# A change to a kernel

A Trainium2 kernel in raw Bass. Each change is traced through the code before it is run; then its result is given, and at the end why.

## The inputs

From the reference program:

~~~python
kernel_name = 'mk_gnn_ffn_d2_gnn_r8_5cd007'
~~~

The reference program's inputs, by name, type and shape:

~~~text
x: float32 [1250, 1024]
src: int32 [20000]
dst: int32 [20000]
edge_weight: float32 [20000]
L0_gnn_bias: float32 [1024]
L0_ffn_router_w: float32 [1024, 8]
L0_ffn_router_b: float32 [8]
L0_ffn_w1: float32 [8, 1024, 1024]
L0_ffn_b1: float32 [8, 1024]
L0_ffn_w2: float32 [8, 512, 1024]
L0_ffn_b2: float32 [8, 1024]
L1_gnn_rms_w: float32 [1024]
L1_gnn_W_down: float32 [1024, 256]
L1_gnn_Wl: float32 [256, 256]
L1_gnn_Wr: float32 [256, 256]
L1_gnn_att: float32 [4, 64]
L1_gnn_W_up: float32 [256, 1024]
L1_ffn_w_gate: float32 [352, 1024]
L1_ffn_w_up: float32 [352, 1024]
L1_ffn_w_down: float32 [1024, 352]
~~~

## The kernel

This version passes the check below. Parts that the changes do not touch are left out, as marked.

~~~python
from contextlib import ExitStack
import concourse.bass as bass
from concourse import mybir
F32 = mybir.dt.float32
F16 = mybir.dt.float16
BF16 = mybir.dt.bfloat16
I32 = mybir.dt.int32
ALU = mybir.AluOpType
ACT = mybir.ActivationFunctionType
AX = mybir.AxisListType
P = 128
N = 1250
D = 1024
E = 20000
KT = D // P
NT = -(-N // P)
LAST = N - (NT - 1) * P
HALF = 512
EP = 125
EJ = E // EP
SLOTS = 4
# ... lines 22 to 24 left out
XE = 8
HID = 512
XS = (N + XE * (P - 1)) // P
# ... lines 28 to 32 left out
FF = 352
# ... lines 34 to 38 left out
def after(engine, sem, value):
    if not isinstance(value, int) or value > 0:
        engine.wait_ge(sem, value)
# ... lines 42 to 46 left out
class Link:
    def __init__(self, engine, sem):
        self.engine, self.sem, self.count = engine, sem, 0
    def __call__(self, instruction):
        self.count += 1
        instruction.then_inc(self.sem, 1)
        self.engine.wait_ge(self.sem, self.count)
def pools(nc, ctx):
    def sb(name, shape, dt=F32):
        return ctx.enter_context(nc.sbuf_tensor(name, shape, dt))
# ... lines 57 to 59 left out
    def sem(name):
        held.append(nc.alloc_semaphore(name))
        return held[-1]
# ... lines 63 to 68 left out
def build_constants(nc, c, src, dst, weight, x, raw):
    with ExitStack() as ctx:
        sb, ps, sem = pools(nc, ctx)
# ... lines 72 to 76 left out
        block = ctx.enter_context(nc.Block())
        @block.gpsimd
        def _(pool):
            nc.gpsimd.iota(c.iota[:], pattern=[[1, D]], base=0, channel_multiplier=0,
                           allow_small_or_imprecise_dtypes=True).then_inc(iotas, 1)
            nc.gpsimd.iota(c.part[:], pattern=[[1, 1]], base=0, channel_multiplier=1,
                           allow_small_or_imprecise_dtypes=True).then_inc(iotas, 1)
        @block.vector
        def _(dve):
            link = Link(dve, step)
            nc.vector.memset(c.x[:, NT - 1, :], 0.0).then_inc(tail_zeroed, 1)
            nc.vector.memset(c.ones[:], 1.0)
            dve.wait_ge(iotas, 2)
            nc.vector.tensor_scalar(c.before[:], c.iota[:, 0:P], c.part[:, 0:1], None, ALU.is_gt)
            link(nc.vector.tensor_scalar(c.ident[:], c.iota[:, 0:P], c.part[:, 0:1], None, ALU.is_equal))
            nc.vector.tensor_scalar(c.big_ident[:], spread(c.ident[:], 1, NH), BIG, None, ALU.mult)
            nc.vector.tensor_copy(c.ident_b[:], c.ident[:])
            link(nc.vector.tensor_copy(row_number_i[:], c.part[0:3 * GH, :]))
            link(nc.vector.tensor_scalar(row_number_i[:], row_number_i[:], GH - 1, None, ALU.bitwise_and))
            link(nc.vector.tensor_copy(row_number[:], row_number_i[:]))
            nc.vector.tensor_scalar(c.row_select[:], spread(c.iota[0:3 * GH, 0:GH], 2, P), row_number[:, 0:1], None, ALU.is_equal)
        @block.sync
        def _(sp):
            sp.dma_start(raw.dst[:], dst.rearrange("(p j) -> p j", p=EP)).then_inc(raw.loaded, 16)
            sp.dma_start(raw.src[:], src.rearrange("(p j) -> p j", p=EP)).then_inc(raw.loaded, 16)
            sp.dma_start(raw.weight[:], weight.rearrange("(p j) -> p j", p=EP)).then_inc(raw.loaded, 16)
            for t in range(NT - 1):
                sp.dma_start(c.x[:, t, :], x[t * P:(t + 1) * P, :]).then_inc(raw.x_loaded, 16)
            sp.wait_ge(tail_zeroed, 1)
            sp.dma_start(c.x[0:LAST, NT - 1, :], x[(NT - 1) * P:N, :]).then_inc(raw.x_loaded, 16)
# ... lines 107 to 132 left out
def sorting_memory(sb, ps, sem, c, name, rows, classes, width, slots):
# ... lines 134 to 140 left out
    k.units_end = sb(name + "_units_end", [P, classes])
# ... lines 142 to 157 left out
def build_weights(nc, c, mix):
    PAIR = 2
    with ExitStack() as ctx:
        sb, ps, sem = pools(nc, ctx)
        part = sb("weight_part", [P, 3, NS])
# ... lines 163 to 172 left out
        block = ctx.enter_context(nc.Block())
        @block.gpsimd
        def _(pool):
            nc.gpsimd.memset(mix[:], 0.0).then_inc(cleared, 1)
        @block.vector
        def _(dve):
# ... lines 179 to 210 left out
        def _(pe):
            def multiply(g, j):
                pe.wait_ge(one_hots, g + 1)
                after(pe, added, g - 1)
                for half in range(2):
                    cols = slice(half * HALF, (half + 1) * HALF)
                    for k in range(SLOTS):
                        for q in range(3):
                            ins = pe.matmul(product[:, j, cols], target[:, j, k, q, :], source[:, j, k, cols],
                                            start=(k == 0 and q == 0), stop=(k == SLOTS - 1 and q == 2))
                ins.then_inc(products, 1)
            multiply(0, 0)
            multiply(1, 1)
            with pe.Fori(1, NG // PAIR) as i:
                for j in range(PAIR):
                    multiply(i * PAIR + j, j)
def pipeline(engine, count, stages, unroll=2):
# ... lines 228 to 233 left out
    end = begin + rounds * unroll
# ... lines 235 to 247 left out
class Normaliser:
    def __init__(self, name, nc, c, sb, ps, sem, keep=None, second_eps=None, all_turned=None):
        self.nc, self.c, self.keep, self.second_eps, self.all_turned = nc, c, keep, second_eps, all_turned
        self.stats = sb(name + "_stats", [P, 2, 2, 6])
        self.moments = sb(name + "_moments", [P, 2, 2])
# ... lines 253 to 262 left out
        self.turned_ps = ps(name + "_normal_turned_ps", [P, 2, KT // 2, P])
# ... lines 264 to 276 left out
    def vector(self, dve, t, j, moments=True, rows=True, quantised=None):
        nc, x = self.nc, self.c.x
        if moments:
# ... lines 280 to 283 left out
            dve.sem_inc(self.stats_awaited, 1)
            nc.vector.bn_aggr(self.moments[:, j, :], self.stats[:, j, :, :]).then_inc(self.moments_ready, 1)
# ... lines 286 to 315 left out
    def tensor(self, pe, t, j):
        pe.wait_ge(self.normal_ready, t + 1)
        for half in range(2):
            after(pe, self.taken, 2 * t + half - 1)
            for k in range(KT // 2):
                b = half * (KT // 2) + k
                cols = slice(b * P, (b + 1) * P)
# ... lines 323 to 325 left out
    def scalar(self, act, t, j):
        for half in range(2):
# ... lines 328 to 334 left out
            self.nc.scalar.copy(target, self.turned_ps[:, half, :, :]).then_inc(self.taken, 1)
def prepare(nc, c, raw, edge_rows, token_rows, q_gate, q_up, q_down, in_rows, down_rows, mixing):
    FB = -(-FF // P)
# ... lines 338 to 341 left out
    with ExitStack() as ctx:
        sb, ps, sem = pools(nc, ctx)
# ... lines 344 to 348 left out
        low = sb("low", [EP, EJ], I32)
        address = sb("address", [EP, EJ], I32)
# ... lines 351 to 361 left out
        norm = Normaliser("mixing", nc, c, sb, ps, sem, all_turned=mixing)
# ... lines 363 to 368 left out
        staged = sb("weight_staged", [P, 2, KT, P])
        turned_ps = ps("weight_turned_ps", [P, 2, 2, KT // 2, P])
# ... lines 371 to 375 left out
        block = ctx.enter_context(nc.Block())
        @block.sync
        def _(sp):
            for n, (w, b, rows) in enumerate(wide_tiles):
                after(sp, wide.done, n - 1)
                sp.dma_start(raw_wide[0:rows, n % 2, :], (q_gate, q_up)[w][b * P:b * P + rows, :]).then_inc(wide_here[n % 2], 16)
            for n in range(THIN):
                after(sp, thin.done, n - 1)
                sp.dma_start(raw_thin[:, n % 2, :], q_down[n * P:(n + 1) * P, :]).then_inc(thin_here[n % 2], 16)
            sp.wait_ge(sorted_rows, 16 * EJ)
            sp.dma_start(c.edges[:].rearrange("p s k -> p (s k)"),
                         edge_rows.rearrange("(p s) k -> p (s k)", p=P)).then_inc(reloaded, 16)
            sp.wait_ge(reloaded, 16)
            sp.wait_ge(tokens_filled, 16 * XS)
        @block.tensor
        def _(pe):
            count_totals(nc, pe, c, k, EP, NT)
            for n in range(WIDE + THIN):
                after(pe, taken, n - 1)
                if n < WIDE:
                    rows = wide_tiles[n][2]
                    pe.wait_ge(wide.done, n + 1)
                    for b in range(KT):
                        ins = pe.transpose(turned_ps[:, n % 2, b // 4, b % 4, 0:rows], level[0:rows, n % 2, b * P:(b + 1) * P],
                                           c.ident[0:rows, 0:rows])
                else:
                    pe.wait_ge(thin.done, n - WIDE + 1)
                    for b in range(FB):
                        cols = min(P, FF - b * P)
                        ins = pe.transpose(turned_ps[0:cols, n % 2, 0, b, :], level_thin[:, n % 2, b * P:b * P + cols], c.ident[:])
# ... lines 406 to 411 left out
        def _(act):
            act.wait_ge(zeros_ready, 1)
            for s in range(XS):
                act.dma_start(token_rows[s * P:(s + 1) * P, :], zeros[:]).then_inc(tokens_filled, 16)
            for n in range(WIDE + THIN):
                act.wait_ge(turned, n + 1)
                after(act, stored[n % 2], stores_before(n))
                if n < WIDE:
                    w, b, rows = wide_tiles[n]
                    nc.scalar.copy(staged[:, n % 2, :, 0:rows],
                                   turned_ps[:, n % 2, :, :, 0:rows].rearrange("p h k r -> p (h k) r")).then_inc(taken, 1)
                    act.wait_ge(taken, n + 1)
                    first = w * FF + b * P
                    act.dma_start(in_rows[:, :, first:first + rows], staged[:, n % 2, :, 0:rows]).then_inc(stored[n % 2], 16)
                else:
                    for b in range(FB):
                        rows = min(P, FF - b * P)
                        ins = nc.scalar.copy(staged[0:rows, n % 2, b, :], turned_ps[0:rows, n % 2, 0, b, :])
# ... lines 430 to 440 left out
        def _(dve):
# ... lines 442 to 446 left out
            dve.wait_ge(raw.loaded, 48)
# ... lines 448 to 454 left out
            link(nc.vector.tensor_copy(row[:, :, 2], raw.weight[:]))
# ... lines 456 to 462 left out
            for n in range(WIDE + THIN):
# ... lines 464 to 476 left out
                if n < NT:
                    norm.vector(dve, n, n % 2, moments=False)
        @block.gpsimd
        def _(pool):
            nc.gpsimd.memset(norm.power[:], -0.5).then_inc(norm.power_ready, 1)
            pool.wait_ge(empty_ready, 1)
            pool.dma_start(edge_rows.rearrange("(p s) k -> p (s k)", p=P),
                           empty_edges[:].rearrange("p s k -> p (s k)")).then_inc(edges_filled, 16)
            pool.wait_ge(edges_filled, 16)
            pool.wait_ge(norm.power_ready, 1)
            pool.wait_ge(number_ready, 1)
            for j in range(EJ):
                pool.indirect_dma_start(out=edge_rows, out_offset=bass.IndirectOffsetOnAxis(ap=address[:, j:j + 1], axis=0),
                                        in_=row[:, j, :], in_offset=None).then_inc(sorted_rows, 16)
                if j % BETWEEN == BETWEEN - 1 and j // BETWEEN < NT:
                    norm.gpsimd(pool, j // BETWEEN, j // BETWEEN % 2)
def mix_and_route(nc, c, mix, mixing, bias, router_w, router_b, token_rows):
    STEPS = 5
    with ExitStack() as ctx:
        sb, ps, sem = pools(nc, ctx)
# ... lines 497 to 499 left out
        norm = Normaliser("routing", nc, c, sb, ps, sem, keep=normal)
        weight = sb("router_weight", [P, KT, XE])
        router_bias = sb("router_bias", [P, XE])
        order = sb("expert_order", [P, XE])
        valid = sb("valid", [P, 1])
        logit = sb("logit", [P, 2, XE])
        best = sb("best", [P, 2, 1])
        first = sb("first", [P, 2, XE])
        member = sb("token_member", [P, XE, NT])
        logit_ps = ps("logit_product", [P, XE])
        k = sorting_memory(sb, ps, sem, c, "token", P, XE, NT, XS)
# ... lines 511 to 514 left out
        loaded = sem("router_loaded")
# ... lines 516 to 519 left out
        block = ctx.enter_context(nc.Block())
        @block.sync
        def _(sp):
            sp.dma_start(bias_rows[:], bias.partition_broadcast(P)).then_inc(bias_loaded, 16)
            sp.dma_start(weight[:], router_w.rearrange("(k p) e -> p k e", p=P)).then_inc(loaded, 16)
            sp.dma_start(router_bias[:], router_b.partition_broadcast(P)).then_inc(loaded, 16)
        @block.gpsimd
        def _(pool):
            nc.gpsimd.memset(norm.power[:], -0.5).then_inc(norm.power_ready, 1)
            pool.wait_ge(norm.power_ready, 1)
            pool.wait_ge(bias_loaded, 16)
            def add_bias(t, j, r):
                tile = c.x[:, bass.ds(t, 1), :]
                nc.gpsimd.tensor_tensor(tile, tile, spread(bias_rows[:], 1, 1), ALU.add).then_inc(biased, 1)
            pipeline(pool, NT, [(2, add_bias), (0, lambda t, j, r: norm.gpsimd(pool, t, j))])
            pool.wait_ge(placed, 1)
            for t in range(NT):
                rows = P if t < NT - 1 else LAST
                pool.indirect_dma_start(out=token_rows, out_offset=bass.IndirectOffsetOnAxis(ap=c.token_place[0:rows, t:t + 1], axis=0),
                                        in_=normal[0:rows, t, :], in_offset=None).then_inc(sent, 16)
            pool.wait_ge(sent, 16 * NT)
        @block.scalar
        def _(act):
            pipeline(act, NT, [(0, lambda t, j, r: norm.scalar(act, t, j))])
        @block.tensor
        def _(pe):
            def multiply(t):
                after(pe, summed, t - 1)
                for half in range(2):
                    cols = slice(half * HALF, (half + 1) * HALF)
                    for b in range(KT):
                        ins = pe.matmul(mixed_ps[:, t % 2, cols], mixing[:, t, b, :], mix[:, b, cols],
                                        start=(b == 0), stop=(b == KT - 1))
                ins.then_inc(mixed, 1)
            def score(t):
                pe.wait_ge(norm.taken, 2 * t + 2)
                after(pe, chosen, STEPS * (t - 1) + 1)
                for b in range(KT):
                    ins = pe.matmul(logit_ps[:], norm.turned_sb[:, t % 2, b, :], weight[:, b, :],
                                    start=(b == 0), stop=(b == KT - 1))
                ins.then_inc(norm.products, 1)
            for t in range(NT + 2):
                if t < NT:
                    multiply(t)
                if t == 0:
                    pe.wait_ge(loaded, 32)
# ... lines 566 to 568 left out
            count_totals(nc, pe, c, k, P, XE)
        @block.vector
        def _(dve):
            link = Link(dve, step)
            link(nc.vector.memset(k.all_one[:], 1.0))
            link(nc.vector.tensor_scalar(order[:], c.iota[:, 0:XE], -1.0, float(XE), ALU.mult, ALU.add))
            link(nc.vector.tensor_scalar(valid[:], c.part[:], float(LAST), None, ALU.is_lt))
            dve.wait_ge(loaded, 32)
            def add_mixed(t, j, r):
                dve.wait_ge(biased, t + 1)
                dve.wait_ge(mixed, t + 1)
                tile = c.x[:, bass.ds(t, 1), :]
                nc.vector.tensor_tensor(tile, tile, mixed_ps[:, j:j + 1, :], ALU.add).then_inc(summed, 1)
                dve.wait_ge(summed, t + 1)
                dve.sem_inc(norm.stats_awaited, 1)
                norm.vector(dve, t, j, rows=False)
            def choose(t, j, r):
                pick = Link(dve, chosen)
                pick.count = t * STEPS
                dve.wait_ge(norm.products, t + 1)
                pick(nc.vector.tensor_tensor(logit[:, j, :], logit_ps[:], router_bias[:], ALU.add))
                pick(nc.vector.tensor_reduce(best[:, j, :], logit[:, j, :], AX.X, ALU.max))
                pick(nc.vector.scalar_tensor_tensor(first[:, j, :], logit[:, j, :], best[:, j, :], order[:], ALU.is_ge, ALU.mult))
                pick(nc.vector.tensor_reduce(best[:, j, :], first[:, j, :], AX.X, ALU.max))
                pick(nc.vector.tensor_scalar(member[:, :, bass.ds(t, 1)], spread(order[:], 2, 1), best[:, j, :], None, ALU.is_equal))
# ... lines 594 to 599 stand in the diff
    with ExitStack() as ctx:
        sb, ps, sem = pools(nc, ctx)
        weight1 = sb("expert_weight1", [P, 2, KT, 2 * HID])
        weight2 = sb("expert_weight2", [P, 2, HB, D])
        bias1 = sb("expert_bias1", [1, 2, 2 * HID])
        bias2 = sb("expert_bias2", [1, 2, D])
        token = sb("slot_token", [P, 2, D])
        token_turned = sb("token_turned", [P, 2, KT, P])
        gate = sb("expert_gate", [P, 2, HID])
        hidden = sb("expert_hidden", [P, 2, HID])
        hidden_turned = sb("hidden_turned", [P, 2, HB, P])
        result = sb("expert_result", [P, 2, D])
        turned_ps = ps("token_turned_ps", [P, KT // 2, P])
        hidden_ps = ps("hidden_ps", [P, 2, 2 * HID])
# ... lines 614 to 707 stand in the diff
        def _(dve):
            def multiply(s, j, r):
                dve.wait_ge(gates, s + 1)
                after(dve, hiddens_turned, s - 1)
# ... lines 712 to 720 stand in the diff
        sb, ps, sem = pools(nc, ctx)
        norm = Normaliser("projecting", nc, c, sb, ps, sem, second_eps=1e-6)
        down = sb("down_weight", [P, KT, HD])
        scale = sb("rms_weight", [P, KT])
        sides = sb("side_weights", [P, HB, 2 * HD])
        gathered = sb("expert_gathered", [P, 2, D])
        narrow = sb("narrow_turned", [P, 2, HB, P])
        score = sb("self_score", [P, 2, HD])
        right_rest = sb("right_rest", [P, 1, HD])
        narrow_ps = ps("narrow_ps", [P, 2, HB, HALF // 2])
        sides_ps = ps("sides_ps", [P, 2, HALF])
        loaded = sem("projection_loaded")
# ... lines 733 to 742 left out
        block = ctx.enter_context(nc.Block())
        @block.sync
        def _(sp):
            sp.dma_start(scale[:], rms_w.rearrange("(k p) -> p k", p=P), allow_slow_non_contiguous=True).then_inc(loaded, 16)
            sp.dma_start(down[:], w_down.rearrange("(k p) f -> p k f", p=P)).then_inc(loaded, 16)
            sp.dma_start(sides[:, :, 0:HD], w_l.rearrange("(k p) f -> p k f", p=P)).then_inc(loaded, 16)
            sp.dma_start(sides[:, :, HD:2 * HD], w_r.rearrange("(k p) f -> p k f", p=P)).then_inc(loaded, 16)
            sp.dma_start(c.att_rows[:], att.rearrange("h d -> (h d)").partition_broadcast(P)).then_inc(loaded, 16)
            for t in range(NT):
                sp.wait_ge(sides_taken, t + 1)
                sp.dma_start(left_rows[t * P:(t + 1) * P, :], both[:, t, 0:HD]).then_inc(stored, 16)
            sp.wait_ge(stored, 16 * NT)
        @block.gpsimd
        def _(pool):
            nc.gpsimd.memset(norm.power[:], -0.5).then_inc(norm.power_ready, 1)
            nc.gpsimd.memset(norm.second[:], norm.second_eps).then_inc(norm.power_ready, 1)
            pool.wait_ge(norm.power_ready, 2)
            for t in range(NT + 1):
                if t < NT:
                    after(pool, updated, t - 1)
                    pool.indirect_dma_start(out=gathered[:, t % 2, :], out_offset=None, in_=expert_rows,
                                            in_offset=bass.IndirectOffsetOnAxis(ap=c.token_place[:, t:t + 1], axis=0)
                                            ).then_inc(rows_here[t % 2], 16)
                if t >= 1:
                    norm.gpsimd(pool, t - 1, (t - 1) % 2)
        @block.vector
        def _(dve):
            dve.wait_ge(loaded, 80)
            for k in range(KT):
                ins = nc.vector.tensor_scalar(down[:, k, :], down[:, k, :], scale[:, k:k + 1], None, ALU.mult)
            ins.then_inc(scaled, 1)
            def update(t, j, r):
                dve.wait_ge(rows_here[j], r * 16 + 16)
                tile = c.x[:, bass.ds(t, 1), :]
                nc.vector.tensor_tensor(tile, tile, gathered[:, j:j + 1, :], ALU.add).then_inc(updated, 1)
                dve.wait_ge(updated, t + 1)
                dve.sem_inc(update_awaited, 1)
                norm.vector(dve, t, j)
            def take(t, j, r):
                dve.wait_ge(sided, t + 1)
                nc.vector.tensor_scalar(both[:, bass.ds(t, 1), :], sides_ps[:, j:j + 1, :], 1.0, None, ALU.mult).then_inc(sides_taken, 1)
                dve.wait_ge(sides_taken, t + 1)
                step = Link(dve, parted)
                step.count = 5 * t
                rest = right_rest[:]
                for q in range(3):
                    part = right_parts[:, bass.ds(t, 1), q * HD:(q + 1) * HD]
                    source = both[:, bass.ds(t, 1), HD:2 * HD] if q == 0 else rest
# ... lines 791 to 793 left out
            pipeline(dve, NT, [(1, update), (0, take)])
# ... lines 795 to 804 left out
        def _(act):
            def take_narrow(t, j, r):
                act.wait_ge(norm.products, t + 1)
                after(act, sided, t - 1)
                nc.scalar.copy(narrow[:, j, :, :], narrow_ps[:, j, :, 0:P]).then_inc(narrow_taken, 1)
            pipeline(act, NT, [(1, lambda t, j, r: norm.scalar(act, t, j)), (0, take_narrow)])
        @block.tensor
        def _(pe):
            pe.wait_ge(scaled, 1)
            def narrow_down(t, j, r):
                pe.wait_ge(norm.taken, 2 * t + 2)
                after(pe, narrow_taken, t - 1)
                for m in range(HB):
                    for k in range(KT):
                        ins = pe.matmul(narrow_ps[:, j, m, 0:P], down[:, k, m * P:(m + 1) * P], norm.turned_sb[:, j, k, :],
                                        start=(k == 0), stop=(k == KT - 1))
# ... lines 821 to 827 left out
            pipeline(pe, NT, [(1, lambda t, j, r: norm.tensor(pe, t, j)), (0, narrow_down), (0, make_sides)])
def attend(nc, c, left_rows, both, right_parts, best, total):
    B, B3, B2 = 6, 3, 2
    with ExitStack() as ctx:
        sb, ps, sem = pools(nc, ctx)
        index = sb("gather_index", [P, B, SLOTS], I32)
# ... lines 834 to 854 left out
        turned_ps = ps("member_turned_ps", [P, SLOTS, 2 * P], BF16)
# ... lines 856 to 871 left out
        S.rows = sem("score_rows_ready")
# ... lines 873 to 885 left out
        block = ctx.enter_context(nc.Block())
        @block.gpsimd
        def _(pool):
            def gather(g, j, r):
                after(pool, S.values, g - B + 1)
                nc.gpsimd.tensor_copy(index[:, j, :], c.source_i[:, bass.ds(g * SLOTS, SLOTS)]).then_inc(S.indexed, 1)
                pool.wait_ge(S.indexed, g + 1)
                pool.sem_inc(S.index_awaited, 1)
                for k in range(SLOTS):
                    pool.indirect_dma_start(out=left[:, j, k, :], out_offset=None, in_=left_rows,
                                            in_offset=bass.IndirectOffsetOnAxis(ap=index[:, j, k:k + 1], axis=0)
# ... lines 897 to 901 left out
            pipeline(pool, NG, [(3, gather), (0, weigh)], unroll=B)
        @block.vector
        def _(dve):
            tile_of = {}
            def load_tile(use):
                def work(g, j, r):
                    tile_of[use] = dve.value_load(c.group_tile[0:1, bass.ds(g, 1)], min_val=0, max_val=NT - 1)
                return work
            def max_of_slot(k):
                def work(g, j, r):
                    dve.wait_ge(S.spread, SLOTS * g + k + 1)
                    nc.vector.tensor_reduce(slot_best[:, j, :, k], spread_ps[:, k % 2, :, :], AX.X, ALU.max
                                            ).then_inc(S.slot_maxed, 1)
                return work
# ... lines 916 to 920 left out
            def raise_best(n):
                def work(g, j, r):
# ... lines 923 to 927 left out
                    if n in (1, 2, 8):
                        mine = best[:, bass.ds(tile_of["best"], 1), :]
# ... lines 930 to 948 left out
                return work
            def accumulate(g, j, r):
# ... lines 951 to 954 left out
                for h in range(NH):
                    mine = total[:, bass.ds(tile, 1), h, :]
# ... lines 957 to 959 left out
            def prepare(g, j, r):
# ... lines 961 to 963 left out
                for k in range(SLOTS):
                    nc.vector.tensor_scalar(member[:, j, k, :], c.iota[:, 0:P], c.edges[:, bass.ds(g * SLOTS + k, 1), 1],
# ... lines 966 to 973 left out
            def score_edges(n):
                def work(g, j, r):
# ... lines 976 to 994 left out
                return work
            pipeline(dve, NG, [(0, max_of_slot(0)), (3, load_tile("right")), (0, max_of_slot(1)), (3, prepare),
# ... lines 997 to 1004 left out
        def _(act):
# ... lines 1006 to 1016 left out
            def take_member(g, j, r):
                act.wait_ge(S.turned, g + 1)
                after(act, S.best_edges, g - B + 1)
                nc.scalar.activation(member_turned[:, j, :, :], turned_ps[:, :, 0:P], ACT.Copy, bias=1.0
                                     ).then_inc(S.turned_taken, 1)
            def leave_members(g, j, r):
                act.wait_ge(S.members, g + 1)
                after(act, S.spread, SLOTS * (g - B + 1))
                nc.scalar.activation(outside[:, j, :, :], member[:, j, :, :], ACT.Copy, bias=-1.0).then_inc(S.outsides, 1)
# ... lines 1026 to 1036 left out
            pipeline(act, NG, [(-1, make_values), (2, take_positive), (3, leave_members), (0, fade_exponential),
                               (1, take_rows), (3, take_member), (0, exponentials)], unroll=B)
        @block.tensor
        def _(pe):
# ... lines 1041 to 1051 left out
            def make_messages(g, j, r):
# ... lines 1053 to 1055 left out
                for k in range(SLOTS):
# ... lines 1057 to 1059 left out
                    ins = pe.matmul(z_ps[:, k, :], c.ident[:], left[:, j, k, :], start=False, stop=True)
                ins.then_inc(S.messages, 1)
            def turn_member(g, j, r):
                pe.wait_ge(S.outsides, g + 1)
                after(pe, S.turned_taken, g)
                for k in range(SLOTS):
                    ins = pe.transpose(turned_ps[:, k, 0:P], outside[:, j, k, :], c.ident_b[:])
# ... lines 1067 to 1082 left out
            def turn_scores(g, j, r):
                pe.wait_ge(S.score_step, SCORE_STEPS * g + SCORE_STEPS)
                after(pe, S.rows_taken, g)
                pe.sem_inc(S.scores_awaited, 1)
                pe.transpose(rows_ps[:, 0:P], score_parts[:, j, :, :].rearrange("p q r -> p (q r)"), c.ident_b[:]
                             ).then_inc(S.rows, 1)
            pipeline(pe, NG, [(0, lambda g, j, r: spread_scores(g, j, 0)), (0, lambda g, j, r: spread_scores(g, j, 1)),
                              (2, make_messages), (-1, sum_up), (1, turn_scores), (3, turn_member), (0, bring_best)], unroll=B)
def attention_output(nc, c, w_up, total, in_rows, down_rows, in_turned, down_turned):
    HB = HD // P
    FB = -(-FF // P)
    with ExitStack() as ctx:
        sb, ps, sem = pools(nc, ctx)
# ... lines 1096 to 1099 left out
        turned_ps = ps("attention_turned_ps", [P, 2, HALF])
        product = ps("attention_product", [P, 2, D])
        loaded = sem("up_loaded")
# ... lines 1103 to 1109 left out
        block = ctx.enter_context(nc.Block())
        @block.sync
        def _(sp):
            sp.dma_start(up[:], w_up.rearrange("(k p) f -> p k f", p=P)).then_inc(loaded, 16)
            sp.dma_start(in_turned[:], in_rows).then_inc(fetched, 16)
            for b in range(FB):
                rows = min(P, FF - b * P)
                sp.dma_start(down_turned[0:rows, b, :], down_rows[b * P:b * P + rows, :]).then_inc(fetched, 16)
            sp.wait_ge(fetched, 16 * (1 + FB))
        @block.vector
        def _(dve):
            def divide(t, j, r):
                link = Link(dve, divided)
                link.count = t * 2
                link(nc.vector.tensor_scalar(denominator[:, j, :], total[:, bass.ds(t, 1), :, HW], 1e-16, None, ALU.add))
                link(nc.vector.reciprocal(denominator[:, j, :], denominator[:, j, :]))
                after(dve, turns, t - 1)
                nc.vector.tensor_tensor(mean[:, j, :, :], total[:, bass.ds(t, 1), :, 0:HW].rearrange("p t h d -> p (t h) d"),
                                        spread(denominator[:, j, :], 2, HW), ALU.mult).then_inc(means, 1)
            def add_product(t, j, r):
                dve.wait_ge(products, t + 1)
                tile = c.x[:, bass.ds(t, 1), :]
                nc.vector.tensor_tensor(tile, tile, product[:, j:j + 1, :], ALU.add).then_inc(summed, 1)
            pipeline(dve, NT, [(1, divide), (0, add_product)])
        @block.scalar
        def _(act):
            def take(t, j, r):
                act.wait_ge(turns, t + 1)
                after(act, products, t - 1)
                nc.scalar.copy(turned[:, j, :, :], turned_ps[:, j, 0:HD].rearrange("p (m e) -> p m e", m=HB)).then_inc(taken, 1)
            pipeline(act, NT, [(0, take)])
        @block.tensor
        def _(pe):
            pe.wait_ge(loaded, 16)
            def turn(t, j, r):
# ... lines 1145 to 1147 left out
                for m in range(HB):
                    ins = pe.transpose(turned_ps[:, j, m * P:(m + 1) * P], flat[:, m * P:(m + 1) * P], c.ident[:])
                ins.then_inc(turns, 1)
            def multiply(t, j, r):
                pe.wait_ge(taken, t + 1)
                after(pe, summed, t - 1)
                for half in range(2):
                    cols = slice(half * HALF, (half + 1) * HALF)
                    for m in range(HB):
                        ins = pe.matmul(product[:, j, cols], turned[:, j, m, :], up[:, m, cols], start=(m == 0), stop=(m == HB - 1))
                ins.then_inc(products, 1)
            pipeline(pe, NT, [(1, turn), (0, multiply)])
class Quantiser:
# ... lines 1161 to 1172 left out
    def vector(self, dve, n, source, target, rows=P):
# ... lines 1174 to 1178 left out
        link.count = n * self.VECTOR
# ... lines 1180 to 1185 left out
        link(v.tensor_scalar(rounder.bitcast(I32), ratio.bitcast(I32), self.EXPONENT, None, ALU.bitwise_and))
# ... lines 1187 to 1190 left out
def quantised_feed_forward(nc, c, in_turned, down_turned, out):
    FB = -(-FF // P)
    with ExitStack() as ctx:
        sb, ps, sem = pools(nc, ctx)
        norm = Normaliser("last", nc, c, sb, ps, sem)
        first = Quantiser("node_quantiser", nc, sb, sem, D)
        norm.normal_ready = first.done
        second = Quantiser("hidden_quantiser", nc, sb, sem, FF)
# ... lines 1199 to 1201 left out
        hidden_turned = sb("last_hidden_turned", [P, 2, FB, P])
        gate_ps = ps("last_gate_ps", [P, HALF])
        up_ps = ps("last_up_ps", [P, HALF])
        hidden_ps = ps("last_hidden_ps", [P, HALF])
        result_ps = ps("last_result_ps", [P, 2, HALF])
# ... lines 1207 to 1209 left out
        hiddens = sem("last_hiddens")
        turns = sem("last_turns")
        taken = sem("last_hidden_taken")
        results = sem("last_results")
        summed = sem("last_summed")
        stored = sem("last_stored")
        block = ctx.enter_context(nc.Block())
        @block.gpsimd
        def _(pool):
            nc.gpsimd.memset(norm.power[:], -0.5).then_inc(norm.power_ready, 1)
            pool.wait_ge(norm.power_ready, 1)
            pipeline(pool, NT, [(0, lambda t, j, r: norm.gpsimd(pool, t, j))])
        @block.vector
        def _(dve):
            def make_hidden(t, j, r):
                dve.wait_ge(gated, t + 1)
                nc.vector.tensor_tensor(gate[:, j, :], gate[:, j, :], gate_ps[:, 0:FF], ALU.mult).then_inc(sized, 1)
                dve.wait_ge(sized, t + 1)
                nc.vector.tensor_tensor(hidden[:, j, :], gate[:, j, :], up_ps[:, 0:FF], ALU.mult).then_inc(hiddens, 1)
                dve.wait_ge(hiddens, t + 1)
                after(dve, turns, t - 1)
                second.vector(dve, t, hidden[:, j, :], level[:, j, :])
            def add_result(t, j, r):
                for half in range(2):
# ... lines 1234 to 1241 stand in the diff
                act.wait_ge(norm.products, t + 1)
                after(act, hiddens, t - 1)
                nc.scalar.activation(gate[:, j, :], gate_ps[:, 0:FF], ACT.Sigmoid).then_inc(gated, 1)
            def take(t, j, r):
                act.wait_ge(turns, t + 1)
                after(act, results, 2 * (t - 1))
                for b in range(FB):
                    rows = min(P, FF - b * P)
                    ins = nc.scalar.copy(hidden_turned[0:rows, j, b, :], hidden_ps[0:rows, b * P:(b + 1) * P])
                ins.then_inc(taken, 1)
            pipeline(act, NT, [(0, squash), (1, lambda t, j, r: norm.scalar(act, t, j)), (-1, take)])
        @block.tensor
        def _(pe):
            def multiply(t, j, r):
                pe.wait_ge(norm.taken, 2 * t + 2)
                after(pe, hiddens, t)
                for side, bank in ((0, gate_ps), (1, up_ps)):
                    for k in range(KT):
                        ins = pe.matmul(bank[:, 0:FF], norm.turned_sb[:, j, k, :], in_turned[:, k, side * FF:(side + 1) * FF],
                                        start=(k == 0), stop=(k == KT - 1))
                ins.then_inc(norm.products, 1)
            def turn_hidden(t, j, r):
                pe.wait_ge(second.done, t + 1)
                after(pe, taken, t)
                for b in range(FB):
                    cols = min(P, FF - b * P)
                    ins = pe.transpose(hidden_ps[0:cols, b * P:(b + 1) * P], level[:, j, b * P:b * P + cols], c.ident[:])
                ins.then_inc(turns, 1)
            def project(t, j, r):
                pe.wait_ge(taken, t + 1)
                for half in range(2):
                    after(pe, summed, 2 * (t - 1) + half + 1)
                    for b in range(FB):
                        rows = min(P, FF - b * P)
                        ins = pe.matmul(result_ps[:, half, :], hidden_turned[0:rows, j, b, :],
                                        down_turned[0:rows, b, half * HALF:(half + 1) * HALF], start=(b == 0), stop=(b == FB - 1))
                    ins.then_inc(results, 1)
            pipeline(pe, NT, [(0, multiply), (1, lambda t, j, r: norm.tensor(pe, t, j)), (-1, turn_hidden), (-1, project)])
        @block.sync
        def _(sp):
            for t in range(NT):
                rows = P if t < NT - 1 else LAST
                sp.wait_ge(summed, 2 * t + 2)
                sp.dma_start(out[t * P:t * P + rows, :], c.x[0:rows, t, :]).then_inc(stored, 16)
            sp.wait_ge(stored, 16 * NT)
def gnn_ffn_kernel(nc, x, src, dst, edge_weight, gnn_bias, router_w, router_b, w1, b1, w2, b2,
                   rms_w, w_down, w_l, w_r, att, w_up, q_gate, q_up, q_down, out):
    edge_rows = nc.dram_tensor("edge_rows", [P * NS, 4], F32, kind="Internal").ap()
    token_rows = nc.dram_tensor("token_rows", [XS * P, D], F32, kind="Internal").ap()
    expert_rows = nc.dram_tensor("expert_rows", [XS * P, D], F32, kind="Internal").ap()
    in_rows = nc.dram_tensor("quantised_in", [P, KT, 2 * FF], F32, kind="Internal").ap()
    down_rows = nc.dram_tensor("quantised_down", [FF, D], F32, kind="Internal").ap()
    left_rows = nc.dram_tensor("left_rows", [NT * P, HD], F32, kind="Internal").ap()
    with ExitStack() as ctx:
        sb, ps, sem = pools(nc, ctx)
        c = Shared()
        c.x = sb("x_nodes", [P, NT, D])
        c.iota = sb("iota", [P, D], F16)
        c.part = sb("part", [P, 1])
        c.ones = sb("ones", [P, P])
        c.before = sb("before", [P, P])
        c.ident = sb("ident", [P, P])
        c.big_ident = sb("big_ident", [P, NH, P], BF16)
        c.row_select = sb("row_select", [3 * GH, GH, P], BF16)
        c.ident_b = sb("ident_b", [P, P], BF16)
        c.edges = sb("edges", [P, NS, 4])
        c.source_i = sb("source_i", [P, NS], I32)
# ... lines 1309 to 1314 stand in the diff
        raw.loaded = sem("edges_loaded")
        with ExitStack() as inner:
            mixing = pools(nc, inner)[0]("mixing_turned", [P, NT, KT, P])
            with ExitStack() as early:
                sbe = pools(nc, early)[0]
                raw.src = sbe("src_i", [EP, EJ], I32)
                raw.dst = sbe("dst_i", [EP, EJ], I32)
                raw.weight = sbe("weight_in", [EP, EJ])
                build_constants(nc, c, src, dst, edge_weight, x, raw)
                prepare(nc, c, raw, edge_rows, token_rows, q_gate, q_up, q_down, in_rows, down_rows, mixing)
            mix = pools(nc, inner)[0]("mix", [P, NT, D])
            build_weights(nc, c, mix)
            mix_and_route(nc, c, mix, mixing, gnn_bias, router_w, router_b, token_rows)
        run_experts(nc, c, w1, b1, w2, b2, token_rows, expert_rows)
        with ExitStack() as inner:
# ... lines 1330 to 1337 left out
            in_turned = sbi("in_turned", [P, KT, 2 * FF])
# ... lines 1339 to 1344 left out
def kernel(**inputs):
# ... lines 1346 to 1357 left out
    return result.results[0]["out"]
~~~

## The check

Each version is built for the chip and then run in the instruction-level simulator with its race detector on. The run must end, and the outputs must be finite and agree with the reference within bounds. A version can fail by a data race, a semaphore race, a deadlock, NaN or inf, wrong values, a read of memory that it has not written, or a refusal by the build. The simulator fills memory that was never written with NaN and refuses most reads of bytes that still belong to an earlier tile.

## Change 1, to the kernel above

~~~diff
--- before.py
+++ after.py
@@ -594,6 +594,7 @@
             pipeline(dve, NT, [(2, add_mixed), (2, lambda t, j, r: norm.vector(dve, t, j, moments=False)), (0, choose)])
             link(nc.vector.tensor_scalar(member[:, :, NT - 1], member[:, :, NT - 1], valid[:, 0:1], None, ALU.mult))
             count_positions(nc, dve, link, k, P, member[:], NT, 7, XS, c.slot_expert[:])
+            nc.vector.tensor_copy(c.expert_end[:], k.units_end[0:1, :])
             nc.vector.tensor_copy(c.token_place[:], k.position[:]).then_inc(placed, 1)
 def run_experts(nc, c, w1, b1, w2, b2, token_rows, expert_rows):
     HB = HID // P
@@ -614,94 +615,126 @@
         hidden_turned_ps = ps("hidden_turned_ps", [P, HB, P])
         result_ps = ps("result_ps", [P, 2, HALF])
         token_loaded = [sem(f"token_loaded{j}") for j in range(2)]
-        first_loaded = [sem(f"first_loaded{j}") for j in range(2)]
-        second_loaded = [sem(f"second_loaded{j}") for j in range(2)]
+        first_loaded = sem("first_loaded")
+        second_loaded = sem("second_loaded")
+        weights_awaited = sem("weights_awaited")
         tokens_turned = sem("tokens_turned")
         tokens_taken = sem("tokens_taken")
         hiddens = sem("hiddens")
+        results = sem("results")
         gates = sem("gates")
         gated = sem("gated")
         hiddens_turned = sem("hiddens_turned")
         hiddens_taken = sem("hiddens_taken")
-        results = sem("results")
         results_taken = sem("results_taken")
         results_stored = [sem(f"results_stored{j}") for j in range(2)]
         block = ctx.enter_context(nc.Block())
+        def hidden_made(slots):
+            return slots + 1
+        def results_made(halves):
+            return halves + 1
+        def load_weights(engine, e, weight, w, bias, b, loaded, made, count):
+            if e >= 2:
+                end = engine.value_load(c.expert_end[0:1, e - 2:e - 1], min_val=0, max_val=XS)
+                engine.wait_ge(made, count(end))
+            if e >= 1:
+                engine.wait_ge(loaded, 32 * e)
+            engine.dma_start(weight[:, e % 2, :, :], w[e].rearrange("(k p) f -> p k f", p=P)).then_inc(loaded, 16)
+            engine.dma_start(bias[:, e % 2, :], b[e:e + 1, :]).then_inc(loaded, 16)
         @block.sync
         def _(sp):
-            def load_first(s, j, r):
-                expert = sp.value_load(c.slot_expert[0:1, bass.ds(s, 1)], min_val=0, max_val=XE - 1)
-                after(sp, tokens_turned, 2 * (s - 1))
-                sp.dma_start(token[:, j, :], token_rows[bass.ds(s * P, P), :]).then_inc(token_loaded[j], 16)
-                after(sp, hiddens, s - 1)
-                sp.dma_start(weight1[:, j, :, :], w1[bass.ds(expert, 1), :, :].rearrange("e (k p) f -> p (e k) f", p=P)
-                             ).then_inc(first_loaded[j], 16)
-                sp.dma_start(bias1[:, j, :], b1[bass.ds(expert, 1), :]).then_inc(first_loaded[j], 16)
-            def load_second(s, j, r):
-                expert = sp.value_load(c.slot_expert[0:1, bass.ds(s, 1)], min_val=0, max_val=XE - 1)
-                after(sp, results, 2 * (s - 1))
-                sp.dma_start(weight2[:, j, :, :], w2[bass.ds(expert, 1), :, :].rearrange("e (k p) f -> p (e k) f", p=P)
-                             ).then_inc(second_loaded[j], 16)
-                sp.dma_start(bias2[:, j, :], b2[bass.ds(expert, 1), :]).then_inc(second_loaded[j], 16)
-            pipeline(sp, XS, [(1, load_first), (0, load_second)])
+            for e in range(XE):
+                load_weights(sp, e, weight1, w1, bias1, b1, first_loaded, hiddens, hidden_made)
+            sp.wait_ge(first_loaded, 32 * XE)
+        @block.gpsimd
+        def _(pool):
+            for e in range(XE):
+                load_weights(pool, e, weight2, w2, bias2, b2, second_loaded, results, lambda end: results_made(end * 2))
+            pool.wait_ge(second_loaded, 32 * XE)
         @block.tensor
         def _(pe):
-            def turn_token(s, j, r, half):
-                if half == 0:
-                    pe.wait_ge(token_loaded[j], r * 16 + 16)
-                after(pe, tokens_taken, 2 * s + half)
-                for k in range(KT // 2):
-                    b = half * (KT // 2) + k
-                    ins = pe.transpose(turned_ps[:, k, :], token[:, j, b * P:(b + 1) * P], c.ident[:])
-                ins.then_inc(tokens_turned, 1)
+            expert_of = {}
+            def find_expert(use):
+                def work(s, j, r):
+                    expert_of[use] = pe.value_load(c.slot_expert[0:1, bass.ds(s, 1)], min_val=0, max_val=XE - 1)
+                return work
+            def await_weights(loaded, expert):
+                pe.wait_ge(loaded, (expert + 1) * 32)
+                pe.sem_inc(weights_awaited, 1)
+            def turn_token(half):
+                def work(s, j, r):
+                    if half == 0:
+                        pe.wait_ge(token_loaded[j], r * 16 + 16)
+                    after(pe, tokens_taken, 2 * s + half)
+                    for k in range(KT // 2):
+                        b = half * (KT // 2) + k
+                        ins = pe.transpose(turned_ps[:, k, :], token[:, j, b * P:(b + 1) * P], c.ident[:])
+                    ins.then_inc(tokens_turned, 1)
+                return work
             def first(s, j, r):
+                expert = expert_of["first"]
                 pe.wait_ge(tokens_taken, 2 * s + 2)
-                pe.wait_ge(first_loaded[j], r * 32 + 32)
                 after(pe, gated, s - 1)
+                await_weights(first_loaded, expert)
+                buffer = bass.ds(expert & 1, 1)
                 for half in range(2):
                     cols = slice(half * HID, (half + 1) * HID)
-                    pe.matmul(hidden_ps[:, j, cols], c.ones[0:1, :], bias1[:, j, cols], start=True, stop=False)
+                    pe.matmul(hidden_ps[:, j, cols], c.ones[0:1, :], bias1[:, buffer, cols], start=True, stop=False)
                     for k in range(KT):
-                        ins = pe.matmul(hidden_ps[:, j, cols], token_turned[:, j, k, :], weight1[:, j, k, cols],
+                        ins = pe.matmul(hidden_ps[:, j, cols], token_turned[:, j, k, :], weight1[:, buffer, k, cols],
                                         start=False, stop=(k == KT - 1))
                 ins.then_inc(hiddens, 1)
-            def second(s, j, r):
+            def turn_hidden(s, j, r):
                 pe.wait_ge(gated, s + 1)
                 after(pe, hiddens_taken, s)
                 for k in range(HB):
                     ins = pe.transpose(hidden_turned_ps[:, k, :], hidden[:, j, k * P:(k + 1) * P], c.ident[:])
                 ins.then_inc(hiddens_turned, 1)
-                pe.wait_ge(second_loaded[j], r * 32 + 32)
+            def second(s, j, r):
+                expert = expert_of["second"]
                 pe.wait_ge(hiddens_taken, s + 1)
+                await_weights(second_loaded, expert)
+                buffer = bass.ds(expert & 1, 1)
                 for half in range(2):
                     cols = slice(half * HALF, (half + 1) * HALF)
                     after(pe, results_taken, 2 * s + half - 1)
-                    pe.matmul(result_ps[:, half, :], c.ones[0:1, :], bias2[:, j, cols], start=True, stop=False)
+                    pe.matmul(result_ps[:, half, :], c.ones[0:1, :], bias2[:, buffer, cols], start=True, stop=False)
                     for k in range(HB):
-                        ins = pe.matmul(result_ps[:, half, :], hidden_turned[:, j, k, :], weight2[:, j, k, cols],
+                        ins = pe.matmul(result_ps[:, half, :], hidden_turned[:, j, k, :], weight2[:, buffer, k, cols],
                                         start=False, stop=(k == HB - 1))
                     ins.then_inc(results, 1)
-            pipeline(pe, XS, [(2, lambda s, j, r: turn_token(s, j, r, 0)), (2, lambda s, j, r: turn_token(s, j, r, 1)),
-                              (1, first), (0, second)])
+            pe.sem_inc(hiddens, hidden_made(0))
+            pe.sem_inc(results, results_made(0))
+            pipeline(pe, XS, [(0, turn_hidden), (2, turn_token(0)), (1, find_expert("first")), (1, first),
+                              (2, turn_token(1)), (0, find_expert("second")), (0, second)])
         @block.scalar
         def _(act):
-            def take_token(s, j, r):
-                for half in range(2):
+            def take_token(half):
+                def work(s, j, r):
                     act.wait_ge(tokens_turned, 2 * s + half + 1)
-                    after(act, hiddens, s - 1)
+                    if half == 0 and (not isinstance(s, int) or s >= 2):
+                        act.wait_ge(hiddens, hidden_made(s - 1))
                     nc.scalar.copy(token_turned[:, j, half * 4:half * 4 + 4, :], turned_ps[:]).then_inc(tokens_taken, 1)
+                return work
             def squash(s, j, r):
-                act.wait_ge(hiddens, s + 1)
+                act.wait_ge(hiddens, hidden_made(s + 1))
                 after(act, gated, s - 1)
                 nc.scalar.activation(gate[:, j, :], hidden_ps[:, j, HID:2 * HID], ACT.Sigmoid).then_inc(gates, 1)
             def take_result(s, j, r):
                 after(act, results_stored[j], r * 16)
                 for half in range(2):
-                    act.wait_ge(results, 2 * s + half + 1)
+                    act.wait_ge(results, results_made(2 * s + half + 1))
                     nc.scalar.copy(result[:, j, half * HALF:(half + 1) * HALF], result_ps[:, half, :]).then_inc(results_taken, 1)
                 act.wait_ge(results_taken, 2 * s + 2)
                 act.dma_start(expert_rows[bass.ds(s * P, P), :], result[:, j, :]).then_inc(results_stored[j], 16)
-            pipeline(act, XS, [(2, take_token), (1, squash), (0, take_result)])
+            def load_token(s, j, r):
+                act.dma_start(token[:, j, :], token_rows[bass.ds(s * P, P), :]).then_inc(token_loaded[j], 16)
+            def load_later(s, j, r):
+                if not isinstance(s, int) or s >= 2:
+                    load_token(s, j, r)
+            load_token(0, 0, 0)
+            load_token(1, 1, 0)
+            pipeline(act, XS, [(2, take_token(0)), (1, squash), (2, take_token(1)), (4, load_later), (0, take_result)])
             for j in range(2):
                 act.wait_ge(results_stored[j], 16 * len(range(j, XS, 2)))
         @block.vector
@@ -712,9 +745,10 @@
                 nc.vector.tensor_tensor(hidden[:, j, :], hidden_ps[:, j, 0:HID], gate[:, j, :], ALU.mult).then_inc(gated, 1)
             def take_hidden(s, j, r):
                 dve.wait_ge(hiddens_turned, s + 1)
-                after(dve, results, 2 * (s - 1))
+                if not isinstance(s, int) or s >= 2:
+                    dve.wait_ge(results, results_made(2 * (s - 1)))
                 nc.vector.tensor_copy(hidden_turned[:, j, :, :], hidden_turned_ps[:]).then_inc(hiddens_taken, 1)
-            pipeline(dve, XS, [(1, multiply), (0, take_hidden)])
+            pipeline(dve, XS, [(0, take_hidden), (1, multiply)])
 def attention_inputs(nc, c, att, w_down, w_l, w_r, rms_w, expert_rows, left_rows, both, right_parts, best, total):
     HB = HD // P
     with ExitStack() as ctx:
@@ -1234,8 +1268,8 @@
                     dve.wait_ge(results, 2 * t + half + 1)
                     tile = c.x[:, bass.ds(t, 1), half * HALF:(half + 1) * HALF]
                     nc.vector.tensor_tensor(tile, tile, result_ps[:, half:half + 1, :], ALU.add).then_inc(summed, 1)
-            pipeline(dve, NT, [(1, lambda t, j, r: norm.vector(dve, t, j, moments=False, quantised=first)), (0, make_hidden),
-                               (-1, add_result), (2, lambda t, j, r: norm.vector(dve, t, j, rows=False))])
+            pipeline(dve, NT, [(0, make_hidden), (2, lambda t, j, r: norm.vector(dve, t, j, rows=False)), (-1, add_result),
+                               (2, lambda t, j, r: norm.vector(dve, t, j, moments=False, quantised=first))])
         @block.scalar
         def _(act):
             def squash(t, j, r):
@@ -1309,6 +1343,7 @@
         c.group_tile = sb("group_tile", [1, NG], I32)
         c.token_place = sb("token_place", [P, NT], I32)
         c.slot_expert = sb("slot_expert", [1, XS], I32)
+        c.expert_end = sb("expert_end", [1, XE], I32)
         c.unit_number = c.iota
         raw = Shared()
         raw.x_loaded = sem("x_loaded")
~~~

### Trace

1. The hunks, in order.
 - Hunk 1 (`mix_and_route`): one added vector copy from `k.units_end[0:1, :]` into `c.expert_end`.
 - Hunk 2 (`run_experts`): weights load once per expert into buffer `e % 2`. `weight1`/`bias1` load from sync, `weight2`/`bias2` from gpsimd. It makes `first_loaded` and `second_loaded` one semaphore each, where each was a list of two, and adds `weights_awaited`. `hiddens` and `results` are offset by 1. Token loads move to the scalar queue and stages are reordered.
 - Hunk 3: `take_hidden` uses the offset `results`, and the vector stage order changes.
 - Hunk 4 (last FFN): vector stages reordered, with rows moved from offset 1 to 2.
 - Hunk 5: `c.expert_end`, [1, 8] I32, 32 bytes.

2. `c.expert_end`: who writes it before it is read? The only writer is the new `tensor_copy`, in the `mix_and_route` block; the readers are `engine.value_load(c.expert_end[0:1, e - 2:e - 1]...)` in the next block. No semaphore is on the copy, but `c.slot_expert` crosses the same block boundary, and buffers freed there are reused, so the boundary carries the order. The body of `count_positions`, which writes `units_end`, is left out. Its name, and the use of `c.iota` as `unit_number`, point to cumulative ends in slots. With XS = (1250 + 8*127)//128 = 17, ends lie in 0..17, which fits `max_val=XS`. The operand is row 0 in SBUF, fp32 to int32, legal for VectorE.

3. Offset semaphores. `pe.sem_inc(hiddens, hidden_made(0))` adds 1 before any matmul, so slots 0..n-1 complete at n+1. `squash(0)` waits for 2, met only by `first(0)`. An expert with `end` 0 waits for 1, met by the `sem_inc`. `results` counts halves: `take_result(0)` waits 2 then 3, and slot 16 waits 34 then 35. All increments of each come from the tensor queue, and the Trainium skill's TensorE page says MATMULs complete in program order. The waits are therefore met in sequence.

4. Can one DMA's increments satisfy a wait meant for another on `first_loaded`? The DMA page warns about two DMAs sharing a semaphore. Here load e begins after `engine.wait_ge(loaded, 32 * e)`, so only the two DMAs of one expert are in flight. The reader waits `(expert + 1) * 32`, which needs all 16 of both. Expert 0 needs 32, expert 3 needs 128, expert 7 needs 256. `second_loaded` is alike. Closed.

5. Can a load overwrite weights still being read? Load e = 2 goes to buffer 0, last used by expert 0. It waits `hiddens >= end[0] + 1`, meaning `first` has finished for all of expert 0's slots. For `weight2` it waits `results >= 2*end[0] + 1`, all halves of those slots. Load e = 7 waits for expert 5. Slots beyond the last end keep a `slot_expert` bounded by 7, as the old load required; the assigning lines are left out. Slots in expert order follow from contiguous ends.

6. Can these loads deadlock the tensor queue? `first(s)` for expert e needs load e, which needs `first` of expert e-2, always earlier slots. `second(s)` needs results of earlier slots only. An empty expert is still loaded, and its end equals the previous one's. No cycle appears.

7. The steady round i.
 - Tensor: `turn_hidden(i)`, `turn_token(0)(i+2)`, `first(i+1)`, `turn_token(1)(i+2)`, `second(i)`.
 - Scalar: half 0 of i+2, `squash(i+1)`, half 1 of i+2, load of i+4, `take_result(i)`.
 - Vector: `take_hidden(i)`, `multiply(i+1)`.
 At i = 5, `turn_hidden(5)` needs `gated` 6, from round 4. `turn_token(0)(7)` needs `tokens_taken` 14, from round 4. `first(6)` needs 14 and `gated` 5. `turn_token(1)(7)` needs 15: scalar's half 0 of slot 7, which needs `hiddens_made(6)`, slots 0..5, finished in round 4. `second(5)` needs `hiddens_taken` 6, whose vector wait is `results_made(8)`, slots 0..3. Its `results_taken` waits are 9 and 10, from `take_result(4)`. Every need is earlier in the round or in a previous one.

8. Buffers in that round. `token_turned[7 % 2]` was read by `first(5)`, covered by `hidden_made(6)`; half 1 lacks the wait, yet it follows half 0 on the same scalar queue. `turned_ps` is one bank, and half 1 is transposed only after half 0 is taken. `hidden_ps` reuse for slot 6 needs slot 4 gated, which is `gated` 5. `hidden_turned[1]` for slot 5 was last read by `second(3)`, covered. `result_ps` halves are separate banks, each taken before rewriting.

9. Token loading: does `load_later(s)` overwrite `token[j]` too soon? In the round of `load_later(9)`, scalar has just passed `act.wait_ge(tokens_turned, 2 * s + half + 1)` with s = 7, half = 1, i.e. 16. Both halves of slot 7, same buffer, are turned. In the prologue slots 0 and 1 are loaded directly and skipped in `load_later`; slot 2 follows slot 0's half 1. Slot 16 follows slot 14. One load per `token_loaded[j]` is outstanding, since slot s-2 was already awaited by the transposes.

10. Legality. `bass.ds(expert & 1, 1)` gives a moving operand [128, 1, 512] against an output of 512 columns: one bank, same element count. The later dims are element steps along the partition, as the SBUF page requires. Whether the builder accepts `&` on a loaded value, or the extra unit dim, is not shown; nothing printed contradicts it. The gpsimd DMAs touch only SBUF and DRAM. `sem_inc(weights_awaited)` is only counted, never waited on.

11. Start of `take_hidden`: could a loop-valued s be 0? The body of `pipeline` is left out, but the old `after(dve, results, 2 * (s - 1))` issued an even lower value in that case, and the vector offsets {0, 1} are unchanged. At s = 1 the integer guard skips the wait, and the first two buffers are fresh.

12. Last FFN. Vector round i is now `make_hidden(i)`, moments(i+2), `add_result(i-1)`, rows(i+2). Tensor round i is `multiply(i)`, turn(i+1), `turn_hidden(i-1)`, `project(i-1)`. Turn(i+1) needs rows(i+1), vector round i-1. `make_hidden(i)` needs `gated` from `multiply(i)`, which needs `norm.taken` of i, scalar round i-1. `add_result(i-1)` needs `project(i-1)`, which follows turn(i+1) and needs `second.done` i, vector round i-1. Rows(i+2) needs gpsimd's work on moments(i+2), and that queue has no other duty here. No cycle.

13. Does rows(i+2) overwrite a normal buffer still being read? Its own waits are left out. Independently, `make_hidden(i)` precedes it and its `gated` wait implies `multiply(i)`, which waited `norm.taken >= 2i+2`: node tile i, the previous owner of that parity, has been turned and taken. Rows 0 and 1 use fresh buffers. Moments(i+2) follows rows(i+1), as before. `c.x` tiles i-1 and i+2 are disjoint.

14. Weighing. No fault was followed to a failure. The riskiest access is the weight overwrite paced by `c.expert_end`, closed by `engine.wait_ge(made, count(end))` together with `engine.wait_ge(loaded, 32 * e)`. What remains is unprinted: the exact contents of `units_end` and builder acceptance of the dynamic matmul operand. The forecast is that it passes.

Verdict before the run: it passes the check (chance of passing: 80 in 100).

### Result

The version passed the check.

## Why change 1 passed

A near version failed with a semaphore race:

~~~text
SemaphoreRace: SP (I-3064) waits for semaphore $105 first_loaded1 >= 128, which can be met part-way through SP (I-3052) (incremented it to 113), SP (I-3053) (incremented it to 129): on hardware the wait may pass before all of it has landed.
~~~

From that version to this one (the hunks that bear on the fault; 2 others are left out):

~~~diff
--- before.py
+++ after.py
@@ -635,27 +634,22 @@
         def results_made(halves):
             return halves + 1
+        def load_weights(engine, e, weight, w, bias, b, loaded, made, count):
+            if e >= 2:
+                end = engine.value_load(c.expert_end[0:1, e - 2:e - 1], min_val=0, max_val=XS)
+                engine.wait_ge(made, count(end))
+            if e >= 1:
+                engine.wait_ge(loaded, 32 * e)
+            engine.dma_start(weight[:, e % 2, :, :], w[e].rearrange("(k p) f -> p k f", p=P)).then_inc(loaded, 16)
+            engine.dma_start(bias[:, e % 2, :], b[e:e + 1, :]).then_inc(loaded, 16)
         @block.sync
         def _(sp):
             for e in range(XE):
-                j = e % 2
-                if e >= 2:
-                    end = sp.value_load(c.expert_end[0:1, e - 2:e - 1], min_val=0, max_val=XS)
-                    sp.wait_ge(hiddens, hidden_made(end))
-                sp.dma_start(weight1[:, j, :, :], w1[e].rearrange("(k p) f -> p k f", p=P)).then_inc(first_loaded[j], 16)
-                sp.dma_start(bias1[:, j, :], b1[e:e + 1, :]).then_inc(first_loaded[j], 16)
-                if e >= 2:
-                    sp.wait_ge(results, results_made(end * 2))
-                sp.dma_start(weight2[:, j, :, :], w2[e].rearrange("(k p) f -> p k f", p=P)).then_inc(second_loaded[j], 16)
-                sp.dma_start(bias2[:, j, :], b2[e:e + 1, :]).then_inc(second_loaded[j], 16)
-            for j in range(2):
-                sp.wait_ge(first_loaded[j], 32 * (XE // 2))
-                sp.wait_ge(second_loaded[j], 32 * (XE // 2))
+                load_weights(sp, e, weight1, w1, bias1, b1, first_loaded, hiddens, hidden_made)
+            sp.wait_ge(first_loaded, 32 * XE)
         @block.gpsimd
         def _(pool):
-            def load_token(s, j, r):
-                after(pool, tokens_turned, 2 * (s - 1))
-                pool.sem_inc(token_awaited, 1)
-                pool.dma_start(token[:, j, :], token_rows[bass.ds(s * P, P), :]).then_inc(token_loaded[j], 16)
-            pipeline(pool, XS, [(0, load_token)])
+            for e in range(XE):
+                load_weights(pool, e, weight2, w2, bias2, b2, second_loaded, results, lambda end: results_made(end * 2))
+            pool.wait_ge(second_loaded, 32 * XE)
         @block.tensor
         def _(pe):
@@ -666,6 +660,5 @@
                 return work
             def await_weights(loaded, expert):
-                pe.wait_ge(loaded[0], ((expert + 2) >> 1) * 32)
-                pe.wait_ge(loaded[1], ((expert + 1) >> 1) * 32 + 1)
+                pe.wait_ge(loaded, (expert + 1) * 32)
                 pe.sem_inc(weights_awaited, 1)
             def turn_token(half):
@@ -713,6 +706,4 @@
             pe.sem_inc(hiddens, hidden_made(0))
             pe.sem_inc(results, results_made(0))
-            pe.sem_inc(first_loaded[1], 1)
-            pe.sem_inc(second_loaded[1], 1)
             pipeline(pe, XS, [(0, turn_hidden), (2, turn_token(0)), (1, find_expert("first")), (1, first),
                               (2, turn_token(1)), (0, find_expert("second")), (0, second)])
~~~

The place most likely to break is the counting of DMA completions on `first_loaded` and `second_loaded`. The deciding rule, from the Trainium skill's DMA page, is that only a DMA's full 16 means its data has landed.

In the near version `pe.sem_inc(first_loaded[1], 1)` adds one. Odd-numbered experts 1, 3, 5 and 7 add 4 * 32, so the end value is 129. The closing wait is still `32 * (XE // 2)` = 128. The message fits: after three experts the count is 97; I-3052 and I-3053, likely the last expert's weight and bias loads, take it to 113 and 129. A wait for 128 can pass with one increment outstanding. The tensor queue's wait allowed for the offset with `+ 1`; the closing wait did not.

The passing version drops that `sem_inc`. Its counts are exact: `(expert + 1) * 32` for the reader and `32 * XE` = 256 at the end, each meaning every increment of the loads it covers. `engine.wait_ge(loaded, 32 * e)` keeps a later expert's DMAs from filling an earlier expert's count on the now shared semaphore. Overwriting is held by `engine.wait_ge(made, count(end))`, with `hiddens` and `results` offset in both the increments and the waits.

The trace in hindsight. The forecast was right. Step 4 decided it: 32, 128 and 256 recount, and only one expert's two DMAs are in flight per semaphore. Step 3 found the offset of `hiddens` and `results` carried into their waits, the consistency the near version lacked on `first_loaded[1]`.



Steps 2 and 5 rested on the left-out `count_positions`, and step 2 also inferred order at the block boundary. Steps 7, 11 and 12 relied on the left-out `pipeline` body. Step 13 noted that waits in `Normaliser.vector` are left out, and argued without them from the printed `gated` and `norm.taken` waits. The pass settles that the build takes `bass.ds(expert & 1, 1)` and the extra unit dimension, and that these ends and orders held in the simulator for this input; it settles nothing about the chip.

To carry over. When a change moves DMA loads onto shared or offset semaphores, recount every wait, the closing one included, as offset plus the full 16 of every DMA it covers, and check that the next load cannot start before the earlier count is complete.
